# A change to a kernel

A Trainium2 kernel in Tile for eight cores. Each change is traced through the code before it is run; then its result is given, and at the end why.

## The inputs

From the reference program:

~~~python
kernel_name = 'mk_decoder_preln_d1_seqx_r4_21a4c3'
~~~

The reference program's inputs, by name, type and shape, before any split over the cores:

~~~text
x: bfloat16 [16, 256, 512]
ctx_2048: bfloat16 [16, 256, 512]
L0_attn_Wqkv: bfloat16 [1536, 512]
L0_attn_bqkv: bfloat16 [1536]
L0_attn_Wo: bfloat16 [512, 512]
L0_attn_bo: bfloat16 [512]
L0_xattn_ssm_kernel: bfloat16 [32, 512]
L0_xattn_D: bfloat16 [32]
L0_ffn_gate_w: bfloat16 [8, 512]
L0_ffn_w1: bfloat16 [8, 512, 2048]
L0_ffn_b1: bfloat16 [8, 2048]
L0_ffn_w2: bfloat16 [8, 2048, 512]
L0_ffn_b2: bfloat16 [8, 512]
~~~

## The kernel

This version passes the check below.

~~~python
import numpy as np
import ml_dtypes
import concourse.bass as bass
import concourse.tile as tile
from concourse import mybir
BF = mybir.dt.bfloat16
F32 = mybir.dt.float32
U32 = mybir.dt.uint32
ALU = mybir.AluOpType
ACTF = mybir.ActivationFunctionType
AX = mybir.AxisListType
GROUPS = [list(range(8))]
EPS = 1e-5
def input_shard_spec():
    ax = ("core_a", "core_b", "hbm")
    return {"x": (ax, None, None), "ctx_2048": (ax, None, None)}
def _consts():
    ident = np.eye(128, dtype=np.float32)
    q = np.arange(128)[:, None]
    k = np.arange(128)[None, :]
    mask = np.where(k > q, -1e30, 0.0).astype(np.float32)
    rot = np.zeros((128, 128), np.float32)
    for h in range(4):
        for d in range(16):
            rot[h * 32 + d + 16, h * 32 + d] = -1.0
            rot[h * 32 + d, h * 32 + d + 16] = 1.0
    p = np.arange(16, dtype=np.float32)
    theta = np.power(np.float32(10000.0), -(np.float32(2.0) ** p) / np.float32(32)).astype(np.float32)
    pos = np.arange(1, 257, dtype=np.float32)[:, None]
    c = pos * theta
    ang = np.concatenate([c, c], axis=-1)
    cos = np.tile(np.cos(ang).T, (4, 1)).astype(np.float32)
    sin = np.tile(np.sin(ang).T, (4, 1)).astype(np.float32)
    return np.concatenate([ident, mask, rot, cos, sin], axis=1).astype(ml_dtypes.bfloat16)
def _ap(view, dims, extra=0):
    return bass.AP(view.tensor, view.offset + extra, [list(view.ap[0])] + [list(d) for d in dims])
def kernel(tc, ins, outs):
    nc = tc.nc
    x, ctx = ins["x"], ins["ctx_2048"]
    wqkv, bqkv, wo, bo = ins["L0_attn_Wqkv"], ins["L0_attn_bqkv"], ins["L0_attn_Wo"], ins["L0_attn_bo"]
    ssm, dvec = ins["L0_xattn_ssm_kernel"], ins["L0_xattn_D"]
    gate_w, w1, b1, w2, b2 = (ins["L0_ffn_" + n] for n in ("gate_w", "w1", "b1", "w2", "b2"))
    out = outs[0]
    cdram = nc.inline_tensor(_consts(), name="consts_tab")
    iota_dram = nc.inline_tensor(np.tile(np.arange(8, dtype=np.float32), (128, 1)), name="iota_tab")
    pe, dve, act, pool = nc.tensor, nc.vector, nc.scalar, nc.gpsimd
    keep = tc.alloc_tile_pool(name="keep", bufs=1)
    dram = tc.alloc_tile_pool(name="dram", bufs=1, space=bass.MemoryType.DRAM)
    early = tc.alloc_tile_pool(name="early", bufs=1)
    ps_sc = tc.alloc_tile_pool(name="ps_sc", bufs=1, space=bass.MemoryType.PSUM)
    ps_g = tc.alloc_tile_pool(name="ps_g", bufs=4, space=bass.MemoryType.PSUM)
    order = tc.manual_schedule()
    order.__enter__()
    ones = keep.tile([128, 128], BF, name="ones")
    ones_m = keep.tile([128, 128], BF, name="ones_m")
    ones_f = keep.tile([128, 128], F32, name="ones_f")
    epst = keep.tile([128, 1], F32, name="epst")
    xn3 = keep.tile([128, 4, 512], BF, name="xn3")
    warm = xn3[:, 0, :]
    pool.memset(warm, 0.5)
    pool.memset(epst[:], EPS)
    cst = keep.tile([128, 896], BF, name="cst")
    x_sb = keep.tile([128, 4, 512], BF, name="x_sb")
    c_sb = early.tile([128, 4, 512], BF, name="c_sb")
    w_sb = [early.tile([128, 2, 512], BF, name=f"w_sb{i}") for i in range(2)]
    kp = early.tile([32, 640], BF, name="kp")
    d_sb = early.tile([32, 1], BF, name="d_sb")
    pad = dram.tile([32, 640], BF, name="pad")
    G = early.tile([128, 32, 512], BF, name="G")
    bq_sb = keep.tile([128, 12], F32, name="bq_sb")
    bo_sb = early.tile([1, 512], BF, name="bo_sb")
    bop = keep.tile([128, 512], BF, name="bop")
    b1_sb = early.tile([128, 128], BF, name="b1_sb")
    gw_sb = early.tile([8, 512], BF, name="gw_sb")
    iota = keep.tile([128, 8], F32, name="iota")
    xr = x.rearrange("b (u p) d -> p (b u) d", p=128)
    nc.sync.dma_start(out=x_sb[:, 0:2, :], in_=xr[:, 0:2, :])
    nc.scalar.dma_start(out=cst[:, 0:384], in_=cdram[:, 0:384])
    nc.sync.dma_start(out=x_sb[:, 2:4, :], in_=xr[:, 2:4, :])
    for i in range(2):
        nc.sync.dma_start(out=w_sb[i][:], in_=wqkv[512 * i : 512 * i + 256, :].rearrange("(r p) c -> p r c", p=128))
    nc.sync.dma_start(out=c_sb[:], in_=ctx.rearrange("b (u p) d -> p (b u) d", p=128))
    nc.scalar.dma_start(out=cst[:, 384:896], in_=cdram[:, 384:896])
    WT = early.tile([128, 4, 1536], BF, name="WT")
    for c0, c1 in ((256, 512), (768, 1024), (1024, 1536)):
        for ct in range(4):
            nc.sync.dma_start_transpose(out=WT[:, ct, c0:c1], in_=wqkv[c0:c1, ct * 128 : ct * 128 + 128])
    act.preload_act_table_set("natural_log_exp_and_others")
    pool.dma_start(out=kp[:, 128:640], in_=ssm[:, :])
    pool.dma_start(out=d_sb[:], in_=dvec[:].unsqueeze(1))
    pool.dma_start(out=bq_sb[:], in_=bqkv.rearrange("(r p) -> p r", p=128), allow_slow_non_contiguous=True)
    bv_bf = early.tile([128, 4], BF, name="bv_bf")
    pool.memset(kp[:, 0:128], 0.0)
    pool.tensor_tensor(out=kp[:, 128:129], in0=kp[:, 128:129], in1=d_sb[:], op=ALU.add)
    pool.dma_start(out=pad[:], in_=kp[:])
    pool.memset(ones[:], 1.0)
    pool.memset(ones_m[:], 1.0 / 512)
    pool.memset(ones_f[:], 1.0)
    negm = [early.tile([128, 2, 128], BF, name=f"negm{r}") for r in range(3)]
    for r in range(3):
        pool.memset(negm[r][:], 0.0)
    pool.memset(bop[:], 0.0)
    pool.tensor_copy(bv_bf[:], bq_sb[:, 8:12])
    pool.dma_start(out=bo_sb[:], in_=bo[:].unsqueeze(0))
    pool.dma_start(out=b1_sb[:], in_=b1.rearrange("e (f p) -> (e f) p", p=128))
    pool.dma_start(out=gw_sb[:], in_=gate_w[:, :])
    pool.dma_start(out=iota[:], in_=iota_dram[:])
    for i in range(4):
        src = bass.AP(pad.tensor if hasattr(pad, "tensor") else pad, i * 8 * 640 + 1, [[1, 128], [640, 8], [1, 512]])
        nc.sync.dma_start(out=G[:, 8 * i : 8 * i + 8, :], in_=src)
    WoT = early.tile([128, 4, 512], BF, name="WoT")
    for ct in range(4):
        nc.sync.dma_start_transpose(out=WoT[:, ct, :], in_=wo[:, ct * 128 : ct * 128 + 128])
    ident = cst[:, 0:128]
    maskd = cst[:, 128:256]
    rot = cst[:, 256:384]
    cos = _ap(cst[:, 384:640], [[0, 2], [1, 256]])
    sin = _ap(cst[:, 640:896], [[0, 2], [1, 256]])
    def heat(n):
        ps = ps_g.tile([128, 512], F32, name="g")
        for _ in range(n):
            pe.matmul(ps[:], warm[:, 0:128], warm, start=True, stop=True)
    def evac(eng, o, i):
        if eng == "A":
            act.copy(o, i)
        elif eng == "P":
            pool.tensor_copy(o, i)
        else:
            dve.tensor_copy(o, i)
    xnT = early.tile([128, 4, 512], BF, name="xnT")
    mv = early.tile([128, 4, 2], F32, name="mv")
    rs = early.tile([128, 4], F32, name="rs")
    xns = [early.tile([128, 512], BF, name=f"xn{t}") for t in range(4)]
    def ln1_stats(hh):
        for tt in (2 * hh, 2 * hh + 1):
            st = early.tile([128, 6], F32, name="st", bufs=2)
            dve.bn_stats(st[:], x_sb[:, tt, :])
            dve.bn_aggr(mv[:, tt, :], st[:])
        rsl = rs[:, 2 * hh : 2 * hh + 2]
        act.activation(rsl, mv[:, 2 * hh : 2 * hh + 2, 1], ACTF.Ln, bias=epst[:])
        act.activation(rsl, rsl, ACTF.Exp, scale=-0.5)
    def ln1_apply(tt):
        dve.tensor_scalar(xns[tt][:], x_sb[:, tt, :], mv[:, tt, 0:1], rs[:, tt : tt + 1], ALU.subtract, ALU.mult)
    def trans4(src, dst, eng):
        tp = ps_g.tile([128, 4, 128], BF, name="g")
        for ct in range(4):
            pe.transpose(tp[:, ct, :], src(ct), ident)
        evac(eng, dst, tp[:])
    def xtrans(tt, eng):
        trans4(lambda ct: xns[tt][:, ct * 128 : ct * 128 + 128], xnT[:, :, tt * 128 : tt * 128 + 128], eng)
    def wtrans(j, eng):
        trans4(lambda ct: w_sb[j // 4][:, j % 4, ct * 128 : ct * 128 + 128], WT[:, :, j * 128 : j * 128 + 128], eng)
    qkT = [None] * 8
    v3 = lambda t: t[:].rearrange("p (b s) -> p b s", b=2)
    rope = {}
    def proj1(j):
        ps = ps_g.tile([128, 512], F32, name="g")
        for ct in range(4):
            pe.matmul(ps[:], WT[:, ct, j * 128 : j * 128 + 128], xnT[:, ct, :], start=ct == 0, stop=ct == 3)
        qs = early.tile([128, 512], BF, name="qs", bufs=2)
        act.activation(qs[:], ps[:], ACTF.Identity, bias=bq_sb[:, j : j + 1])
        qc = early.tile([128, 512], BF, name="qc", bufs=3)
        pool.tensor_tensor(out=v3(qc), in0=v3(qs), in1=cos, op=ALU.mult)
        qn = early.tile([128, 512], BF, name="qn", bufs=3)
        dve.tensor_tensor(out=v3(qn), in0=v3(qs), in1=sin, op=ALU.mult)
        rope[j] = (qc, qn)
    def proj2(j):
        qc, qn = rope[j]
        ps2 = ps_g.tile([128, 512], F32, name="g")
        pe.matmul(ps2[:], rot, qn[:], start=True, stop=True)
        qt = early.tile([128, 512], BF, name=f"qk{j}")
        dve.tensor_tensor(out=qt[:], in0=ps2[:], in1=qc[:], op=ALU.add)
        qkT[j] = qt
    V = early.tile([128, 4, 512], BF, name="V")
    def vproj(tt, eng):
        ps = ps_g.tile([128, 512], F32, name="g")
        for ct in range(4):
            pe.matmul(ps[:], xnT[:, ct, tt * 128 : tt * 128 + 128], WT[:, ct, 1024:1536], start=ct == 0, stop=ct == 3)
        evac(eng, V[:, tt, :], ps[:])
    ctxT = early.tile([128, 4, 12, 64], BF, name="ctxT")
    crs = [None] * 4
    def crev(tt):
        crs[tt] = early.tile([128, 4, 128], BF, name="cr", bufs=2)
        dve.tensor_copy(crs[tt][:], _ap(c_sb[:, tt, 127:128], [[128, 4], [-1, 128]]))
    def ctrans(tt, eng):
        b, hh = tt // 2, tt % 2
        tp = ps_g.tile([128, 4, 128], BF, name="g")
        for ct in range(4):
            pe.transpose(tp[:, ct, :], crs[tt][:, ct, :], ident)
        o = _ap(ctxT[:, 0, 0, b * 32 + hh * 16 : b * 32 + hh * 16 + 1], [[768, 4], [1, 16], [64, 8]])
        evac(eng, o, tp[:].rearrange("p m (h i) -> p m h i", i=8))
    kv = [None] * 4
    def ctail():
        dve.tensor_copy(ctxT[:, :, 8:12, :], ctxT[:, :, 0:4, :])
    def pairs(mt, eng):
        t = early.tile([128, 2304], BF, name=f"kv{mt}")
        base = ctxT[:, mt, 0, 0:1]
        eng.tensor_tensor(
            out=_ap(t[:, 0:1], [[512, 4], [1, 512]]),
            in0=_ap(base, [[0, 4], [1, 512]]),
            in1=_ap(base, [[64, 4], [1, 512]]),
            op=ALU.mult,
        )
        eng.tensor_tensor(out=t[:, 2048:2304], in0=_ap(base, [[1, 256]]), in1=_ap(base, [[1, 256]], extra=256), op=ALU.mult)
        kv[mt] = t
    Y = keep.tile([128, 4, 2, 2, 576], BF, name="Y")
    def conv(lt, h4, eng):
        ps = ps_g.tile([128, 4, 36, 2], F32, name="g")
        for hi in range(4):
            h = 4 * h4 + hi
            for a in range(lt + 1):
                pe.matmul(
                    ps[:, hi, :, :],
                    G[:, h, (lt - a) * 128 : (lt - a) * 128 + 128],
                    _ap(kv[a][:, h : h + 1], [[64, 36], [32, 2]]),
                    start=a == 0,
                    stop=a == lt,
                )
        o = _ap(Y[:, lt, 0, h4 // 4, 4 * (h4 % 4) : 4 * (h4 % 4) + 1], [[1, 4], [16, 36], [1152, 2]])
        evac(eng, o, ps[:])
    def bo_prep():
        tpb = ps_g.tile([128, 512], F32, name="g")
        for j in range(4):
            pe.matmul(tpb[0:1, :], bv_bf[:, j : j + 1], WoT[:, j, :], start=j == 0, stop=j == 3)
        dve.tensor_tensor(out=bop[0:1, :], in0=tpb[0:1, :], in1=bo_sb[:], op=ALU.add)
    gwT = keep.tile([128, 4, 8], BF, name="gwT")
    b1T = keep.tile([128, 8, 16], F32, name="b1T")
    def gate_prep():
        tp = ps_g.tile([128, 4, 8], BF, name="g")
        for ct in range(4):
            pe.transpose(tp[:, ct, :], gw_sb[:, ct * 128 : ct * 128 + 128], ident[0:8, 0:8])
        dve.tensor_copy(gwT[:], tp[:])
        tp = ps_g.tile([128, 128], BF, name="g")
        pe.transpose(tp[:], b1_sb[:], ident)
        dve.tensor_copy(b1T[:].rearrange("p e f -> p (e f)"), tp[:])
    yT = [early.tile([128, 4, 256], BF, name=f"yT{b}") for b in range(2)]
    rounds = [(b, j) for b in range(2) for j in range(4)]
    def qk(r):
        b, j = rounds[r]
        return qkT[j], qkT[4 + j], b * 256
    def hrows(hf):
        return [slice(64 * hf + 32 * gi, 64 * hf + 32 * gi + 32) for gi in range(2)]
    def s_mm(r, hf):
        qT, kT, t0 = qk(r)
        sc = ps_sc.tile([128, 2, 512], F32, name="s1")
        mm = []
        for gi, pr in enumerate(hrows(hf)):
            mm.append((sc[:, gi, 0:128], qT[pr, t0 : t0 + 128], kT[pr, t0 : t0 + 128], True, False))
        for gi, pr in enumerate(hrows(hf)):
            mm.append((sc[:, gi, 128:384], qT[pr, t0 + 128 : t0 + 256], kT[pr, t0 : t0 + 256], False, False))
        return sc, mm
    def s_post(r, hf, sc):
        for gi in range(2):
            o = _ap(sc[:, gi, 0:128], [[256, 2], [1, 128]])
            pe.matmul(o, ident, _ap(maskd, [[0, 2], [1, 128]]), start=False, stop=True)
        nm = negm[r % 3]
        for u in range(2):
            lo, hi = (0, 128) if u == 0 else (128, 384)
            dve.tensor_reduce(
                out=_ap(nm[:, u, 64 * hf : 64 * hf + 1], [[32, 2]]), in_=sc[:, :, lo:hi], axis=AX.X, op=ALU.max, negate=True
            )
    def st_mm(r, hf):
        qT, kT, t0 = qk(r)
        s2 = ps_sc.tile([128, 2, 512], F32, name="s2")
        mm = []
        for gi, pr in enumerate(hrows(hf)):
            mm.append((s2[:, gi, 0:256], kT[pr, t0 : t0 + 128], qT[pr, t0 : t0 + 256], True, False))
        for gi, pr in enumerate(hrows(hf)):
            mm.append((s2[:, gi, 256:384], kT[pr, t0 + 128 : t0 + 256], qT[pr, t0 + 128 : t0 + 256], False, False))
        return s2, mm
    def st_post(r, hf, s2, mT):
        for gi, pr in enumerate(hrows(hf)):
            pe.matmul(s2[:, gi, 0:256], ones[pr, :], mT[pr, :], start=False, stop=False)
        for gi, pr in enumerate(hrows(hf)):
            pe.matmul(s2[:, gi, 256:384], ones[pr, :], mT[pr, 128:256], start=False, stop=True)
        pt = early.tile([128, 2, 384], BF, name="pt", bufs=4)
        act.activation(pt[:], s2[:, :, 0:384], ACTF.Exp, scale=float(1.0 / np.sqrt(np.float32(32))))
        dv = _ap(pt[:, 0, 0:1], [[384, 2], [256, 2], [1, 128]])
        pool.affine_select(dv, dv, [[0, 2], [0, 2], [1, 128]], ALU.is_ge, 0.0, base=0, channel_multiplier=-1)
        return pt
    def emit(mm):
        for o, l, rr, st, sp in mm:
            pe.matmul(o, l, rr, start=st, stop=sp)
    def s_half(r, hf):
        sc, mm = s_mm(r, hf)
        emit(mm)
        s_post(r, hf, sc)
    def s_st(r, hf, mT):
        if r == 7:
            s2, mm = st_mm(r, 1 - hf)
            emit(mm)
            return st_post(r, 1 - hf, s2, mT)
        sc, ma = s_mm(r + 1, hf)
        s2, mb = st_mm(r, 1 - hf)
        emit(ma[:2] + mb[:2] + ma[2:] + mb[2:])
        pt = st_post(r, 1 - hf, s2, mT)
        s_post(r + 1, hf, sc)
        return pt
    def m_transpose(r):
        tp = ps_g.tile([128, 2, 128], BF, name="g")
        for u in range(2):
            pe.transpose(tp[:, u, :], negm[r % 3][:, u, :], ident)
        mT = early.tile([128, 256], BF, name="mT", bufs=2)
        dve.tensor_copy(mT[:], tp[:].rearrange("p a b -> p (a b)"))
        return mT
    def av(r, PT):
        b, j = rounds[r]
        yp = ps_g.tile([128, 512], F32, name="g")
        for kt in range(2):
            for num in range(2):
                for g in range(4):
                    p = PT[g // 2]
                    rhs = p[:, g % 2, 0:256] if kt == 0 else p[:, g % 2, 256:384]
                    c = 256 * num + (0 if kt == 0 else 128)
                    h0 = (4 * j + g) * 32
                    lhsT = V[:, 2 * b + kt, h0 : h0 + 32] if num == 0 else ones[:, 0:32]
                    pe.matmul(
                        yp[32 * g : 32 * g + 32, c : c + (256 if kt == 0 else 128)],
                        lhsT,
                        rhs,
                        start=(kt == 0 and num == 0),
                        stop=(kt == 1 and num == 1),
                        tile_position=(0, 32 * g),
                    )
        rec = early.tile([128, 256], F32, name="rec", bufs=2)
        act.activation(rec[:], yp[:, 256:512], ACTF.Ln)
        act.activation(rec[:], rec[:], ACTF.Exp, scale=-1.0)
        dve.tensor_tensor(out=yT[b][:, j, :], in0=yp[:, 0:256], in1=rec[:], op=ALU.mult)
    x1T = [keep.tile([128, 4, 256], BF, name=f"x1T{b}") for b in range(2)]
    C = {}
    lg = keep.tile([128, 4, 8], F32, name="lg")
    perm = lambda t: t.rearrange("p l (h i) -> p l i h", i=8)
    def proj_a1(c):
        b, u = c
        ps = ps_g.tile([128, 4, 128], F32, name="g")
        C[c] = {"ps": ps}
        for lt in range(4):
            ls = slice(lt * 128, lt * 128 + 128)
            pe.matmul(ps[:, lt, :], x_sb[:, 2 * b + u, ls], ident, start=lt == 0, stop=False)
            pe.matmul(ps[:, lt, :], bop[:, ls], ones[:], start=False, stop=False)
            for j in range(3):
                pe.matmul(ps[:, lt, :], WoT[:, j, ls], yT[b][:, j, 128 * u : 128 * u + 128], start=False, stop=False)
    def proj_a2(c):
        b, u = c
        for lt in range(4):
            ls = slice(lt * 128, lt * 128 + 128)
            pe.matmul(C[c]["ps"][:, lt, :], WoT[:, 3, ls], yT[b][:, 3, 128 * u : 128 * u + 128], start=False, stop=lt == 3)
    def proj_b1(c):
        d = C[c]
        d["x0"] = keep.tile([128, 4, 128], BF, name="x0T", bufs=4)
        act.copy(d["x0"][:].rearrange("p l (i h) -> p l i h", i=8), perm(d["ps"][:]))
    def proj_b2(c):
        d = C[c]
        d["sq"] = keep.tile([128, 4, 128], BF, name="sq", bufs=3)
        if c[0] == 0:
            act.activation(d["sq"][:], d["x0"][:], ACTF.Square)
        else:
            dve.tensor_tensor(out=d["sq"][:], in0=d["x0"][:], in1=d["x0"][:], op=ALU.mult)
    S = {}
    def ln_s(k, g):
        n = 128 * len(g)
        st = ps_g.tile([128, 2, n], F32, name="g")
        for i, (src, sq) in enumerate(g):
            o = slice(128 * i, 128 * i + 128)
            for lt in range(4):
                pe.matmul(st[:, 0, o], ones_m[:], src[:, lt, :], start=i == 0 and lt == 0, stop=False)
        for i, (src, sq) in enumerate(g):
            o = slice(128 * i, 128 * i + 128)
            for lt in range(4):
                pe.matmul(st[:, 1, o], ones_m[:], sq[:, lt, :], start=False, stop=lt == 3 and i == len(g) - 1)
        S[k] = (st, n)
    def ln_x(k):
        st, n = S[k]
        mb = keep.tile([128, 256], BF, name="mb", bufs=3)
        m2 = keep.tile([128, 256], F32, name="m2", bufs=3)
        rb = keep.tile([128, 256], BF, name="rb", bufs=3)
        act.activation(m2[:, 0:n], st[:, 0, :], ACTF.Square)
        act.copy(mb[:, 0:n], st[:, 0, :])
        dve.scalar_tensor_tensor(out=m2[:, 0:n], in0=st[:, 1, :], scalar=EPS, in1=m2[:, 0:n], op0=ALU.add, op1=ALU.subtract)
        S[k] = (mb, m2, rb, n)
    def ln_y(k):
        mb, m2, rb, n = S[k]
        act.activation(m2[:, 0:n], m2[:, 0:n], ACTF.Ln)
        act.activation(rb[:, 0:n], m2[:, 0:n], ACTF.Exp, scale=-0.5)
    def ln_b(k, i, src, dst):
        mb, m2, rb, n = S[k]
        o = slice(128 * i, 128 * i + 128)
        xc = keep.tile([128, 4, 128], BF, name="xc", bufs=2)
        dve.tensor_tensor(out=xc[:], in0=src, in1=_ap(mb[:, o], [[0, 4], [1, 128]]), op=ALU.subtract)
        dve.tensor_tensor(out=dst, in0=xc[:], in1=_ap(rb[:, o], [[0, 4], [1, 128]]), op=ALU.mult)
    def ln2_s(b):
        ln_s(b, [(C[b, u]["x0"], C[b, u]["sq"]) for u in range(2)])
    def ln2_b(c):
        qx = C[c]["qx"] = keep.tile([128, 4, 192], BF, name="qx", bufs=2)
        ln_b(c[0], c[1], C[c]["x0"][:], qx[:, :, 0:128])
        dve.tensor_copy(qx[:, :, 128:192], qx[:, :, 0:64])
    def xa1(c, n):
        b, u = c
        A = keep.tile([128, 2, 5, 128], BF, name="A", bufs=3)
        B = keep.tile([128, 2, 3, 128], BF, name="B", bufs=3)
        q0 = C[c]["qx"][:, 2 * n, 0:1]
        y0 = Y[:, 2 * n, b, u, 0:1]
        (pool if c[0] == 0 or n == 0 else dve).tensor_tensor(
            out=B[:],
            in0=_ap(y0, [[2304, 2], [128, 3], [1, 128]], extra=128),
            in1=_ap(q0, [[192, 2], [16, 3], [1, 128]], extra=16),
            op=ALU.mult,
        )
        dve.tensor_tensor(
            out=A[:, :, 0:4, :],
            in0=_ap(y0, [[2304, 2], [128, 4], [1, 128]]),
            in1=_ap(q0, [[192, 2], [0, 4], [1, 128]]),
            op=ALU.mult,
        )
        dve.tensor_tensor(
            out=A[:, :, 4, :].rearrange("p l (t x) -> p l t x", t=2),
            in0=_ap(y0, [[2304, 2], [0, 2], [1, 64]], extra=512),
            in1=_ap(q0, [[192, 2], [64, 2], [1, 64]]),
            op=ALU.mult,
        )
        C[c]["AB", n] = (A, B)
    def xa2(c, n):
        A, B = C[c]["AB", n]
        if n == 1:
            C[c]["px"] = ps_g.tile([128, 4, 128], F32, name="g")
        ps = C[c]["px"]
        for q in range(2):
            lt = 2 * n + q
            pe.matmul(ps[:, lt, :], ident, C[c]["x0"][:, lt, :], start=True, stop=False)
            pe.matmul(ps[:, lt, :], ident, A[:, q, 0, :], start=False, stop=False)
            for d in range(1, 5):
                k = 16 * (8 - d)
                pe.matmul(ps[:, lt, 16 * d : 128], ident, A[:, q, d, 0:k], start=False, stop=False)
                pe.matmul(ps[:, lt, 0 : 16 * d], ident, A[:, q, d, k:128], start=False, stop=False)
            for d in range(3):
                pe.matmul(ps[:, lt, :], ident, B[:, q, d, :], start=False, stop=d == 2)
    def xa3(c):
        b, u = c
        o = x1T[b][:, :, 128 * u : 128 * u + 128]
        sq = C[c]["sq3"] = keep.tile([128, 4, 128], BF, name="sq", bufs=3)
        act.copy(perm(o), C[c]["px"][:].rearrange("p l (i h) -> p l i h", i=8))
        if c[0] == 0:
            act.activation(sq[:], o, ACTF.Square)
        else:
            dve.tensor_tensor(out=sq[:], in0=o, in1=o, op=ALU.mult)
    def ln3_s(c):
        b, u = c
        ln_s(c, [(x1T[b][:, :, 128 * u : 128 * u + 128], C[c]["sq3"])])
    def ln3_b(c):
        b, u = c
        tt = 2 * b + u
        ln_b(c, 0, x1T[b][:, :, 128 * u : 128 * u + 128], xn3[:, :, 128 * tt : 128 * tt + 128])
    def logits(c):
        tt = 2 * c[0] + c[1]
        ps = ps_g.tile([128, 8], F32, name="g")
        for lt in range(4):
            pe.matmul(ps[:], xn3[:, lt, tt * 128 : tt * 128 + 128], gwT[:, lt, :], start=lt == 0, stop=lt == 3)
        dve.tensor_copy(lg[:, tt, :], ps[:])
    heat(8)
    ln1_stats(0)
    ln1_stats(1)
    wtrans(0, "A")
    wtrans(1, "A")
    ln1_apply(0)
    ln1_apply(1)
    xtrans(0, "A")
    xtrans(1, "A")
    ln1_apply(2)
    ln1_apply(3)
    wtrans(4, "D")
    xtrans(2, "D")
    xtrans(3, "A")
    wtrans(5, "D")
    proj1(0)
    crev(0)
    crev(1)
    proj1(4)
    ctrans(0, "D")
    proj2(0)
    ctrans(1, "D")
    proj1(1)
    crev(2)
    crev(3)
    proj2(4)
    order.__exit__(None, None, None)
    order = tc.manual_schedule(engines={mybir.EngineType.PE, mybir.EngineType.SP, mybir.EngineType.Pool})
    order.__enter__()
    L = lambda f, *a: (lambda: f(*a))
    convs = [L(conv, lt, h4, "DAAA"[(lt + h4) % 4]) for h4 in range(8) for lt in range(4)]
    cv = iter(convs)
    K = lambda n: [next(cv) for _ in range(n)]
    lead = [L(s_half, 0, 0), L(proj1, 5), L(ctrans, 2, "D"), L(ctrans, 3, "A"), L(ctail), L(s_half, 0, 1), L(pairs, 3, pool)]
    lead += [L(proj2, 1), L(proj1, 2), L(proj2, 5), L(pairs, 0, dve), L(vproj, 0, "A"), L(proj1, 6)]
    c00, c01, c10, c11 = (0, 0), (0, 1), (1, 0), (1, 1)
    fills = [
        [[L(vproj, 1, "A")], [L(proj2, 2), L(vproj, 2, "A")], [L(proj2, 6), L(pairs, 1, dve)], [L(proj1, 3)]],
        [[L(proj1, 7)], [L(proj2, 3), L(vproj, 3, "A")], [L(proj2, 7), L(pairs, 2, dve)], K(2)],
        [K(1), K(3), K(1), K(2)],
        [K(1), K(3), [], K(1) + [L(bo_prep), L(gate_prep)]],
        [K(1), K(3), [], [L(f, c) for c in (c00, c01) for f in (proj_a1, proj_a2, proj_b1, proj_b2)]],
        [[L(ln2_s, 0), L(ln_x, 0)], K(2) + [L(ln_y, 0)], K(1) + [L(ln2_b, c00)], [L(xa1, c00, 1), L(xa1, c00, 0)] + K(2)],
        [K(1) + [L(ln2_b, c01)], [L(xa2, c00, 1), L(xa2, c00, 0)], K(1), [L(xa3, c00)] + K(1)],
        [K(1), [L(ln3_s, c00), L(ln_x, c00)] + K(1), [L(ln_y, c00)] + K(1), K(1)],
    ]
    tailc = list(cv)
    Q = [lead]
    for f in Q[0]:
        f()
    pend = None
    for r in range(8):
        f0, f1, f2, f3 = fills[r]
        mT = m_transpose(r)
        for f in f0:
            f()
        p1 = s_st(r, 0, mT)
        for f in f1:
            f()
        p0 = s_st(r, 1, mT)
        pts = [p0, p1]
        for f in f2:
            f()
        if pend is not None:
            av(*pend)
        for f in f3:
            f()
        pend = (r, pts)
    av(*pend)
    for f in tailc[:3]:
        f()
    proj_a1(c10)
    for f in tailc[3:]:
        f()
    proj_a1(c11)
    proj_a2(c10)
    proj_b1(c10)
    proj_a2(c11)
    proj_b1(c11)
    xa1(c01, 1)
    proj_b2(c10)
    xa1(c01, 0)
    proj_b2(c11)
    xa2(c01, 1)
    ln2_s(1)
    ln_x(1)
    xa2(c01, 0)
    ln_y(1)
    ln2_b(c10)
    xa3(c01)
    xa1(c10, 1)
    xa1(c10, 0)
    ln3_s(c01)
    xa2(c10, 1)
    ln2_b(c11)
    xa1(c11, 1)
    ln_x(c01)
    ln3_b(c00)
    xa1(c11, 0)
    logits(c00)
    ln_y(c01)
    xa2(c10, 0)
    xa3(c10)
    xa2(c11, 1)
    ln3_s(c10)
    ln_x(c10)
    ln_y(c10)
    ln3_b(c01)
    xa2(c11, 0)
    xa3(c11)
    ln3_b(c10)
    logits(c01)
    ln3_s(c11)
    ln_x(c11)
    ln_y(c11)
    logits(c10)
    lsum = keep.tile([128, 8], F32, name="lsum")
    dve.tensor_reduce(out=lsum[:], in_=lg[:, 0:3, :].rearrange("p t e -> p e t"), axis=AX.X, op=ALU.add)
    ln3_b(c11)
    logits(c11)
    ps = ps_g.tile([128, 8], F32, name="g")
    pe.matmul(ps[:], ones_f[:], lsum[:], start=True, stop=False)
    pe.matmul(ps[:], ones_f[:], lg[:, 3, :], start=False, stop=True)
    part = keep.tile([128, 8], F32, name="part")
    dve.tensor_copy(part[:], ps[:])
    allp = keep.tile([128, 8, 8], F32, name="allp")
    with tc.collective(replica_groups=GROUPS, shared_outs=[allp[:]], sems=1) as cc:
        (recv,) = cc.sems
        inc = cc.remote_dma_broadcast_einops(allp[:], part[:], remote_sem=recv, repeat="R p f -> S p R f")
        cc.wait_inc(recv, inc, acquire=[allp[:]])
    tot = keep.tile([128, 8], F32, name="tot")
    dve.tensor_reduce(out=tot[:], in_=allp[:].rearrange("p r e -> p e r"), axis=AX.X, op=ALU.add)
    mx = keep.tile([128, 8], F32, name="mx")
    ix = keep.tile([128, 8], U32, name="ix")
    dve.max(out=mx[:], in_=tot[:])
    dve.max_index(out=ix[:], in_max=mx[:], in_values=tot[:])
    early.release()
    ffn = tc.alloc_tile_pool(name="ffn", bufs=1, reuse_waits="tile")
    W1 = [ffn.tile([128, 4, 2048], BF, name=f"W1_{e}") for e in range(2)]
    W2 = [ffn.tile([128, 16, 512], BF, name=f"W2_{e}") for e in range(2)]
    hT = [ffn.tile([128, 16, 512], BF, name=f"hT{e}") for e in range(2)]
    b2s = ffn.tile([128, 2, 512], BF, name="b2s")
    es = [nc.sync.value_load(ix[0:1, k : k + 1], min_val=0, max_val=7) for k in range(2)]
    for k in range(2):
        src = w1[bass.ds(es[k], 1), :, :].rearrange("o (c p) f -> p (o c) f", p=128)
        cs = (0, 256, 512, 1024, 1536, 2048) if k == 0 else (0, 1024, 2048)
        for c0, c1 in zip(cs, cs[1:]):
            nc.sync.dma_start(out=W1[k][:, :, c0:c1], in_=src[:, :, c0:c1])
    for k in range(2):
        src = w2[bass.ds(es[k], 1), :, :].rearrange("o (f p) d -> p (o f) d", p=128)
        for c in range(4):
            nc.sync.dma_start(out=W2[k][:, 4 * c : 4 * c + 4, :], in_=src[:, 4 * c : 4 * c + 4, :])
    for k in range(2):
        nc.sync.dma_start(out=b2s[:, k, :], in_=b2[bass.ds(es[k], 1), :].to_broadcast([128, 512]))
    ixf = keep.tile([128, 8], F32, name="ixf")
    dve.tensor_copy(ixf[:], ix[:])
    lsel = []
    b1s = []
    for k in range(2):
        oh = keep.tile([128, 8], F32, name=f"oh{k}")
        dve.tensor_scalar(oh[:], iota[:], ixf[:, k : k + 1], None, ALU.is_equal)
        t = keep.tile([128, 16, 8], F32, name=f"b1m{k}")
        dve.tensor_tensor(out=t[:], in0=b1T[:].rearrange("p e f -> p f e"), in1=_ap(oh[:], [[0, 16], [1, 8]]), op=ALU.mult)
        bs = keep.tile([128, 16], F32, name=f"b1s{k}")
        dve.tensor_reduce(out=bs[:], in_=t[:], axis=AX.X, op=ALU.add)
        b1s.append(bs)
        t2 = keep.tile([128, 4, 8], F32, name=f"lgm{k}")
        dve.tensor_tensor(out=t2[:], in0=lg[:], in1=_ap(oh[:], [[0, 4], [1, 8]]), op=ALU.mult)
        ls_ = keep.tile([128, 4], F32, name=f"ls{k}")
        dve.tensor_reduce(out=ls_[:], in_=t2[:], axis=AX.X, op=ALU.add)
        lsel.append(ls_)
    ld = keep.tile([128, 4], F32, name="ld")
    dve.tensor_tensor(out=ld[:], in0=lsel[0][:], in1=lsel[1][:], op=ALU.subtract)
    th = keep.tile([128, 4], F32, name="th")
    act.activation(th[:], ld[:], ACTF.Tanh, scale=0.5)
    rw = keep.tile([128, 2, 4], F32, name="rw")
    dve.tensor_scalar(rw[:, 0, :], th[:], 0.5, 0.5, ALU.mult, ALU.add)
    dve.tensor_scalar(rw[:, 1, :], th[:], -0.5, 0.5, ALU.mult, ALU.add)
    heat(14)
    for e in range(2):
        for ft in range(16):
            ps = ps_g.tile([128, 512], F32, name="g")
            for kt in range(4):
                pe.matmul(ps[:], W1[e][:, kt, ft * 128 : ft * 128 + 128], xn3[:, kt, :], start=kt == 0, stop=kt == 3)
            act.activation(hT[e][:, ft, :], ps[:], ACTF.Gelu_apprx_tanh, bias=b1s[e][:, ft : ft + 1])
    res = []
    for tt in range(4):
        b, u = tt // 2, tt % 2
        tp = ps_g.tile([128, 4, 128], BF, name="g")
        for lt in range(4):
            pe.transpose(tp[:, lt, :], x1T[b][:, lt, u * 128 : u * 128 + 128], ident)
        r = ffn.tile([128, 512], F32, name="res", bufs=2)
        r2 = ffn.tile([128, 512], F32, name=f"resb{tt}")
        dve.scalar_tensor_tensor(
            out=r[:], in0=b2s[:, 0, :], scalar=rw[:, 0, tt : tt + 1], in1=tp[:].rearrange("p a b -> p (a b)"), op0=ALU.mult, op1=ALU.add
        )
        dve.scalar_tensor_tensor(
            out=r2[:], in0=b2s[:, 1, :], scalar=rw[:, 1, tt : tt + 1], in1=r[:], op0=ALU.mult, op1=ALU.add
        )
        res.append(r2)
    ov = out.rearrange("(r b) (u p) d -> b u p r d", b=2, u=2)
    for tt in range(4):
        b, u = tt // 2, tt % 2
        cols = [(0, 512)] if tt < 3 else [(0, 256), (256, 512)]
        ps = ps_g.tile([128, 512], F32, name="g")
        for ft in range(16):
            pe.matmul(ps[:], hT[0][:, ft, tt * 128 : tt * 128 + 128], W2[0][:, ft, :], start=ft == 0, stop=ft == 15)
        mid = ffn.tile([128, 512], F32, name="mid", bufs=1)
        dve.scalar_tensor_tensor(out=mid[:], in0=ps[:], scalar=rw[:, 0, tt : tt + 1], in1=res[tt][:], op0=ALU.mult, op1=ALU.add)
        for c0, c1 in cols:
            w = c1 - c0
            ps = ps_g.tile([128, 512], F32, name="g")
            for ft in range(16):
                pe.matmul(ps[:, 0:w], hT[1][:, ft, tt * 128 : tt * 128 + 128], W2[1][:, ft, c0:c1], start=ft == 0, stop=ft == 15)
            fin = ffn.tile([128, w], BF, name=f"fin{tt}_{c0}")
            dve.scalar_tensor_tensor(
                out=fin[:], in0=ps[:, 0:w], scalar=rw[:, 1, tt : tt + 1], in1=mid[:, c0:c1], op0=ALU.mult, op1=ALU.add
            )
            every = ffn.tile([128, 8, w], BF, name=f"every{w}", bufs=2)
            with tc.collective(replica_groups=GROUPS, shared_outs=[every[:]], sems=1) as cc:
                (recv,) = cc.sems
                inc = cc.remote_dma_broadcast_einops(every[:], fin[:], remote_sem=recv, repeat="R p f -> S p R f")
                cc.wait_inc(recv, inc, acquire=[every[:]])
            nc.sync.dma_start(out=ov[b, u][:, :, c0:c1], in_=every[:])
    order.__exit__(None, None, None)
    ffn.release()
    ps_g.release()
    ps_sc.release()
    dram.release()
    keep.release()
~~~

## The check

Each version is built for the chip and then run in the instruction-level simulator with its race detector on. The run must end, and the outputs must be finite and agree with the reference within bounds. A version can fail by a data race, a semaphore race, a deadlock, NaN or inf, wrong values, a read of memory that it has not written, or a refusal by the build. The simulator fills memory that was never written with NaN and refuses most reads of bytes that still belong to an earlier tile. Tile gives a tile its slot at its first write; tiles of one tag take their slots in the order in which the code first writes them, while other ready work may be reordered; a deadlock over slots is found when the kernel is built. The race detector takes semaphore waits and drains, with what follows from them, as order. Queue order serves between TensorE's matmuls and transposes, except in the row-tile case below; on another engine it does not order a compute instruction's write after an earlier compute instruction's read, whatever the distance. It also counts as data races, when nothing orders them, two engines on one PSUM bank and 32-partition quadrant, reads included; two matmuls from different row tiles of one tiling mode into one bank and quadrant; and two Pool instructions in which different Q7 cores both read or both write the same 16 partitions, the cores being counted from each operand's start partition. A wait on an engine's compute instruction covers its earlier compute instructions. Most reads of SBUF or PSUM bytes last written under another tensor's name are refused, padding included.

## Change 1, to the kernel above

~~~diff
--- before.py
+++ after.py
@@ -375,8 +375,8 @@
         m2 = keep.tile([128, 256], F32, name="m2", bufs=3)
         rb = keep.tile([128, 256], BF, name="rb", bufs=3)
         act.activation(m2[:, 0:n], st[:, 0, :], ACTF.Square)
-        act.copy(mb[:, 0:n], st[:, 0, :])
         dve.scalar_tensor_tensor(out=m2[:, 0:n], in0=st[:, 1, :], scalar=EPS, in1=m2[:, 0:n], op0=ALU.add, op1=ALU.subtract)
+        dve.tensor_copy(mb[:, 0:n], st[:, 0, :])
         S[k] = (mb, m2, rb, n)
     def ln_y(k):
         mb, m2, rb, n = S[k]
@@ -472,16 +472,16 @@
     xtrans(3, "A")
     wtrans(5, "D")
     proj1(0)
+    proj1(4)
     crev(0)
     crev(1)
-    proj1(4)
+    proj2(0)
     ctrans(0, "D")
-    proj2(0)
+    proj1(1)
+    proj2(4)
     ctrans(1, "D")
-    proj1(1)
     crev(2)
     crev(3)
-    proj2(4)
     order.__exit__(None, None, None)
     order = tc.manual_schedule(engines={mybir.EngineType.PE, mybir.EngineType.SP, mybir.EngineType.Pool})
     order.__enter__()
@@ -499,10 +499,10 @@
         [K(1), K(3), [], K(1) + [L(bo_prep), L(gate_prep)]],
         [K(1), K(3), [], [L(f, c) for c in (c00, c01) for f in (proj_a1, proj_a2, proj_b1, proj_b2)]],
         [[L(ln2_s, 0), L(ln_x, 0)], K(2) + [L(ln_y, 0)], K(1) + [L(ln2_b, c00)], [L(xa1, c00, 1), L(xa1, c00, 0)] + K(2)],
-        [K(1) + [L(ln2_b, c01)], [L(xa2, c00, 1), L(xa2, c00, 0)], K(1), [L(xa3, c00)] + K(1)],
-        [K(1), [L(ln3_s, c00), L(ln_x, c00)] + K(1), [L(ln_y, c00)] + K(1), K(1)],
+        [K(1) + [L(ln2_b, c01)], [L(xa2, c00, 1)] + K(1), K(1) + [L(xa2, c00, 0), L(xa3, c00)], K(2)],
+        [K(2) + [L(ln3_s, c00), L(ln_x, c00)], K(2) + [L(ln_y, c00)], [L(xa1, c01, 1), L(xa1, c01, 0), L(ln3_b, c00)], [L(proj_a1, c10), L(proj_a1, c11)]],
     ]
-    tailc = list(cv)
+    assert next(cv, None) is None
     Q = [lead]
     for f in Q[0]:
         f()
@@ -525,51 +525,42 @@
             f()
         pend = (r, pts)
     av(*pend)
-    for f in tailc[:3]:
-        f()
-    proj_a1(c10)
-    for f in tailc[3:]:
-        f()
-    proj_a1(c11)
+    xa2(c01, 1)
     proj_a2(c10)
     proj_b1(c10)
     proj_a2(c11)
     proj_b1(c11)
-    xa1(c01, 1)
     proj_b2(c10)
-    xa1(c01, 0)
     proj_b2(c11)
-    xa2(c01, 1)
+    xa2(c01, 0)
     ln2_s(1)
     ln_x(1)
-    xa2(c01, 0)
     ln_y(1)
     ln2_b(c10)
-    xa3(c01)
     xa1(c10, 1)
     xa1(c10, 0)
+    xa3(c01)
+    ln2_b(c11)
     ln3_s(c01)
     xa2(c10, 1)
-    ln2_b(c11)
     xa1(c11, 1)
     ln_x(c01)
-    ln3_b(c00)
-    xa1(c11, 0)
-    logits(c00)
     ln_y(c01)
     xa2(c10, 0)
     xa3(c10)
+    xa1(c11, 0)
     xa2(c11, 1)
+    logits(c00)
+    xa2(c11, 0)
+    xa3(c11)
     ln3_s(c10)
     ln_x(c10)
     ln_y(c10)
     ln3_b(c01)
-    xa2(c11, 0)
-    xa3(c11)
-    ln3_b(c10)
     logits(c01)
     ln3_s(c11)
     ln_x(c11)
+    ln3_b(c10)
     ln_y(c11)
     logits(c10)
     lsum = keep.tile([128, 8], F32, name="lsum")
@@ -598,8 +589,9 @@
     W2 = [ffn.tile([128, 16, 512], BF, name=f"W2_{e}") for e in range(2)]
     hT = [ffn.tile([128, 16, 512], BF, name=f"hT{e}") for e in range(2)]
     b2s = ffn.tile([128, 2, 512], BF, name="b2s")
-    es = [nc.sync.value_load(ix[0:1, k : k + 1], min_val=0, max_val=7) for k in range(2)]
+    es = []
     for k in range(2):
+        es.append(nc.sync.value_load(ix[0:1, k : k + 1], min_val=0, max_val=7))
         src = w1[bass.ds(es[k], 1), :, :].rearrange("o (c p) f -> p (o c) f", p=128)
         cs = (0, 256, 512, 1024, 1536, 2048) if k == 0 else (0, 1024, 2048)
         for c0, c1 in zip(cs, cs[1:]):
@@ -657,29 +649,33 @@
         )
         res.append(r2)
     ov = out.rearrange("(r b) (u p) d -> b u p r d", b=2, u=2)
-    for tt in range(4):
-        b, u = tt // 2, tt % 2
-        cols = [(0, 512)] if tt < 3 else [(0, 256), (256, 512)]
+    def y0(tt):
         ps = ps_g.tile([128, 512], F32, name="g")
         for ft in range(16):
             pe.matmul(ps[:], hT[0][:, ft, tt * 128 : tt * 128 + 128], W2[0][:, ft, :], start=ft == 0, stop=ft == 15)
         mid = ffn.tile([128, 512], F32, name="mid", bufs=1)
         dve.scalar_tensor_tensor(out=mid[:], in0=ps[:], scalar=rw[:, 0, tt : tt + 1], in1=res[tt][:], op0=ALU.mult, op1=ALU.add)
-        for c0, c1 in cols:
-            w = c1 - c0
-            ps = ps_g.tile([128, 512], F32, name="g")
-            for ft in range(16):
-                pe.matmul(ps[:, 0:w], hT[1][:, ft, tt * 128 : tt * 128 + 128], W2[1][:, ft, c0:c1], start=ft == 0, stop=ft == 15)
-            fin = ffn.tile([128, w], BF, name=f"fin{tt}_{c0}")
-            dve.scalar_tensor_tensor(
-                out=fin[:], in0=ps[:, 0:w], scalar=rw[:, 1, tt : tt + 1], in1=mid[:, c0:c1], op0=ALU.mult, op1=ALU.add
-            )
-            every = ffn.tile([128, 8, w], BF, name=f"every{w}", bufs=2)
-            with tc.collective(replica_groups=GROUPS, shared_outs=[every[:]], sems=1) as cc:
-                (recv,) = cc.sems
-                inc = cc.remote_dma_broadcast_einops(every[:], fin[:], remote_sem=recv, repeat="R p f -> S p R f")
-                cc.wait_inc(recv, inc, acquire=[every[:]])
-            nc.sync.dma_start(out=ov[b, u][:, :, c0:c1], in_=every[:])
+        return mid
+    def y1(tt, mid, c0, c1):
+        w = c1 - c0
+        ps = ps_g.tile([128, 512], F32, name="g")
+        for ft in range(16):
+            pe.matmul(ps[:, 0:w], hT[1][:, ft, tt * 128 : tt * 128 + 128], W2[1][:, ft, c0:c1], start=ft == 0, stop=ft == 15)
+        fin = ffn.tile([128, w], BF, name=f"fin{tt}_{c0}")
+        dve.scalar_tensor_tensor(
+            out=fin[:], in0=ps[:, 0:w], scalar=rw[:, 1, tt : tt + 1], in1=mid[:, c0:c1], op0=ALU.mult, op1=ALU.add
+        )
+        return fin
+    for tt in range(4):
+        mid = y0(tt)
+        cols = [(0, 512)] if tt < 3 else [(0, 256), (256, 512)]
+        ev = [ffn.tile([128, 8, c1 - c0], BF, name=f"every{len(cols)}", bufs=2) for c0, c1 in cols]
+        with tc.collective(replica_groups=GROUPS, shared_outs=[e[:] for e in ev], sems=len(cols)) as cc:
+            for (c0, c1), e, sem in zip(cols, ev, cc.sems):
+                fin = y1(tt, mid, c0, c1)
+                inc = cc.remote_dma_broadcast_einops(e[:], fin[:], remote_sem=sem, repeat="R p f -> S p R f")
+                cc.wait_inc(sem, inc, acquire=[e[:]])
+                nc.sync.dma_start(out=ov[tt // 2, tt % 2][:, :, c0:c1], in_=e[:])
     order.__exit__(None, None, None)
     ffn.release()
     ps_g.release()
~~~

### Trace

1. The hunks in order.
- `ln_x`: `act.copy(mb…)` becomes `dve.tensor_copy(mb…)` after the `scalar_tensor_tensor`; it touches tag `mb` and the `st` bank.
- Opening order: `proj1(4)`, `crev`, `proj2(0)`, `ctrans`, `proj1(1)` and `proj2(4)` move; tags `g`, `qs`, `qc`, `qn`, `cr`.
- `fills[6]` and `fills[7]`: conv counts change; `xa2`, `xa3(c00)`, `ln3_s(c00)`, `ln_x(c00)`, `ln_y(c00)`, `xa1(c01)`, `ln3_b(c00)` and `proj_a1(c10/c11)` move; tags `g`, `A`, `B`, `sq`, `mb`, `m2`, `rb`, `xc`.
- `tailc` becomes an assert.
- Tail order changes; same tags plus `qx`.
- The second `value_load` moves after the `W1[0]` loads.
- The output loop is split into `y0`/`y1`; one collective per `tt`, two semaphores at `tt`=3, tags `every1`/`every2`, with compute and the output DMA inside the block.

2. `ln_x`. ACT reads `st[:, 0, :]` and writes `m2`; DVE reads `st[:, 1, :]` and `m2`; then DVE reads `st[:, 0, :]` into bf16 SBUF. VectorE may read PSUM, and each DVE instruction has one PSUM tensor input. Does ACT collide with DVE in the bank? The Trainium skill's PSUM page counts reads against reads as a collision, but the DVE `scalar_tensor_tensor` depends on ACT through `m2`, and the copy touches the same tracked bank tile, which Tile serializes between engines. `mb` has the same consumers as before, so the hunk closes.

3. Opening order, every engine manual. PE: proj1(0), proj1(4), rot(0), transpose cr0, proj1(1), rot(4), transpose cr1. ACT: qs0, qs4, qs1. DVE: qn0, qn4, crev0, crev1, add0, evac0, qn1, add4, evac1, crev2, crev3. Pool: qc0, qc4, qc1.
- `cr` has 2 slots: crev(2) needs ctrans(0) finished and crev(3) needs ctrans(1). Both evacuations stand earlier on DVE, and the PE transposes wait on crev0 and crev1.
- `qs` has 2 slots: qs1 takes the slot of qs0 after qc0 and qn0, both earlier.
- `qc`/`qn` have 3 slots for 0, 4, 1; proj1(5) then reuses those of 0, whose readers, rot(0) and add0, are earlier.
- `g`: the fifth tile (proj1(1)) needs proj1(0)'s bank, which ACT frees with qs0. There is no cycle.
- The lead's `s_half(0, 0)` finds `qkT[0]` and `qkT[4]` set, and `ctrans` 2 and 3 find `crs` set.

4. Does the assert hold? `convs` has 8·4 = 32 entries. K totals: `fills[1]` 2; `fills[2]` 1+3+1+2 = 7 (9); `fills[3]` 1+3+1 = 5 (14); `fills[4]` 1+3 = 4 (18); `fills[5]` 2+1+2 = 5 (23); `fills[6]` 1+1+1+2 = 5 (28); `fills[7]` 2+2 = 4 (32). No `next` overruns and the assert sees None.

5. Does `xa1(c01, …)` in `fills[7]` f2 read an unwritten `Y`? It reads u=1, written by convs 16 to 31 (`h4 // 4` = 1). f0 and f1 emit the last four before f2. `qx` for c01 comes from `ln2_b(c01)` in `fills[6]` f0. For c00, u=0 needs convs 0 to 15, done before `fills[5]` f3. The reads are covered.

6. `A`/`B`, 3 slots, first writes: (c00,1) s0, (c00,0) s1, (c01,1) s2, (c01,0) s0, (c10,1) s1, (c10,0) s2, (c11,1) s0, (c11,0) s1.
- (c01,0) needs `xa2(c00,1)`, in round 6 f1.
- (c10,1) needs `xa2(c00,0)`, round 6 f2.
- (c10,0) needs `xa2(c01,1)`, the first line after the final `av`.
- (c11,1) needs `xa2(c01,0)`, earlier.
- (c11,0) needs `xa2(c10,1)`, two blocks earlier in the new tail.
Each freeing PE read precedes any PE wait on the new tile, so Pool and PE do not circle.

7. `sq`, 3 slots: b2(c00) s0, b2(c01) s1, xa3(c00) s2, b2(c10) s0, b2(c11) s1, xa3(c01) s2, xa3(c10) s0, xa3(c11) s1. xa3(c01) needs `ln3_s(c00)`, round 7 f0; the last two need `ln2_s(1)`, earlier on PE. `qx`, 2 slots: c10 needs xa1(c00), c11 needs xa1(c01); both are earlier.

8. `m2`/`mb`/`rb`, 3 slots: 0, c00, 1, c01, c10, c11.
- c01 takes the slot of 0, last read by `ln2_b(c01)`, round 6.
- c10 takes that of c00, last read by `ln3_b(c00)`, now in round 7 f2.
- c11 takes that of 1, last read by `ln2_b(c11)`, before `ln3_s(c01)`.
`rb` is first written in `ln_y`, in the same key order. `ln3_b(c10)` stands after `ln_x(c10)` and `ln_y(c10)`, so `S[c10]` is the four-element tuple and its `rb` is written.

9. `ps_g`, 4 banks, is the tight spot. In round 7 f3 `proj_a1(c10)` and `proj_a1(c11)` hold two banks; `av(7)` takes the third and `xa2(c01, 1)` the fourth. Does anything need a fifth before a release? `proj_a2(c10)` needs no new bank; it waits for `yT[1][:, 3, :]`, produced from `yp` by ACT and DVE, which need no PE work. `proj_b1(c10)` and `proj_b1(c11)` then free two. `ln2_s(1)` meets at most the c01 `px`. Later, in code order, a `px` meets at most one `st` or one `logits` bank. In round 6 the c00 `px` lives across a conv, the half-round and another conv, at most two or three banks. There is no slot deadlock.

10. Does `proj_a1` in f3 read unwritten `yT`? It reads j = 0, 1, 2 of b=1; `av(6)`, with `rounds[6]` = (1, 2), stands just before f3. j=3 is left to `proj_a2` after `av(7)`.

11. Do the split groups clear each other's bits? `proj_a1` sets `start` only at lt 0 and keeps its own bank until `proj_a2`. In `xa2`, each lt starts after the previous lt's group has finished, so clearing the bank's bits costs no sum. The Trainium skill's PSUM page says `first_mm` clears bits, not data. This closes for lt 2, 3, then 0, 1.

12. Final logits: `lsum` takes `lg[:, 0:3, :]`, written by c00, c01 and c10 before it; c11 follows as `lg[:, 3, :]`. `ln3_b(c00)` precedes `logits(c00)`. The early write into `xn3[:, :, 0:128]` follows `heat(8)`, a tracked read, and `heat(14)` comes after it.

13. `value_load`: `es[0]` is loaded before the `W1[0]` slices and `es[1]` before the `W1[1]` slices; `W2` and `b2s` use both afterwards. `ix` is a `keep` tile never rewritten.

14. Output loop. tt=0..2: one `[128, 8, 512]` tile under `every1`, 8192 bytes × 2. tt=3: two `[128, 8, 256]` tiles under `every2`, 4096 × 2. The bytes equal those of `every512`/`every256`. tt=2 reuses the slot of tt=0 after its output DMA, a tracked accessor. At tt=3 both tiles fit both slots, and `zip` gives each its own semaphore, so one send cannot meet the other's wait.

15. Can compute inside the block deadlock? At tt=3 the order is fin0, send0, wait0, store0, fin1, send1, wait1. If send1 queues behind wait0, every core has already issued send0, so wait0 is met. `y1` depends only on `hT`, `W2`, `mid` and a PSUM bank, none of them on a peer inside the same collective. `mid` has one buffer; both `y1` calls read it before the next `y0`. The store follows `cc.wait_inc(…, acquire=[e[:]])` for that same `e`. How the ready signal is placed is not judged.

16. The riskiest new accesses are the four simultaneous `g` banks after `av(7)`, closed by `proj_a2(c10)` taking no new bank before `proj_b1(c10)`, and the work inside the collective, closed by a separate semaphore and acquire per tile. No fault was found; the residue is the unseen collective machinery. The forecast is a pass.

Verdict before the run: it passes the check (chance of passing: 82 in 100).

### Result

The version passed the check.

## Why change 1 passed

A near version read memory that it had not written, or went out of bounds:

~~~text
concourse.bass_interp.WorkerFailure: Worker process crashed during simulation: 1 (exit code 1), 2 (exit code 1), 3 (exit code 1), 4 (exit code 1), 5 (exit code 1), 6 (exit code 1), 7 (exit code 1), 8 (exit code 1)
Worker 1 raised RuntimeError: Attempt to read data for sbuf tensor yT1_197 (id: 44) accessed memory that's uninitialized
(The other workers' errors are in this exception's `raised`, and on stderr.)
~~~

From that version to this one:

~~~diff
--- before.py
+++ after.py
@@ -500,8 +500,8 @@
         [K(1), K(3), [], [L(f, c) for c in (c00, c01) for f in (proj_a1, proj_a2, proj_b1, proj_b2)]],
         [[L(ln2_s, 0), L(ln_x, 0)], K(2) + [L(ln_y, 0)], K(1) + [L(ln2_b, c00)], [L(xa1, c00, 1), L(xa1, c00, 0)] + K(2)],
-        [K(1) + [L(ln2_b, c01)], [L(xa2, c00, 1), L(xa2, c00, 0)], K(1), [L(xa3, c00)] + K(1)],
-        [K(1), [L(ln3_s, c00), L(ln_x, c00)] + K(1), [L(ln_y, c00), L(proj_a1, c10)], [L(proj_a1, c11)] + K(1)],
+        [K(1) + [L(ln2_b, c01)], [L(xa2, c00, 1)] + K(1), K(1) + [L(xa2, c00, 0), L(xa3, c00)], K(2)],
+        [K(2) + [L(ln3_s, c00), L(ln_x, c00)], K(2) + [L(ln_y, c00)], [L(xa1, c01, 1), L(xa1, c01, 0), L(ln3_b, c00)], [L(proj_a1, c10), L(proj_a1, c11)]],
     ]
-    tailc = list(cv)
+    assert next(cv, None) is None
     Q = [lead]
     for f in Q[0]:
@@ -526,6 +526,5 @@
         pend = (r, pts)
     av(*pend)
-    for f in tailc[:2]:
-        f()
+    xa2(c01, 1)
     proj_a2(c10)
     proj_b1(c10)
@@ -534,21 +533,16 @@
     proj_b2(c10)
     proj_b2(c11)
-    for f in tailc[2:]:
-        f()
+    xa2(c01, 0)
     ln2_s(1)
     ln_x(1)
-    xa1(c01, 1)
-    xa1(c01, 0)
     ln_y(1)
-    xa2(c01, 1)
     ln2_b(c10)
-    xa2(c01, 0)
     xa1(c10, 1)
     xa1(c10, 0)
+    xa3(c01)
     ln2_b(c11)
-    xa3(c01)
+    ln3_s(c01)
     xa2(c10, 1)
     xa1(c11, 1)
-    ln3_s(c01)
     ln_x(c01)
     ln_y(c01)
@@ -557,4 +551,5 @@
     xa1(c11, 0)
     xa2(c11, 1)
+    logits(c00)
     xa2(c11, 0)
     xa3(c11)
@@ -562,7 +557,5 @@
     ln_x(c10)
     ln_y(c10)
-    ln3_b(c00)
     ln3_b(c01)
-    logits(c00)
     logits(c01)
     ln3_s(c11)
~~~

Rounds 1 to 7 each run `f2`, then `av(*pend)` for the previous round, then `f3`. `proj_a1` reads `yT[b][:, j, …]` for `j in range(3)`. `rounds[4]` to `rounds[7]` are batch 1 with j = 0 to 3, so `yT[1]` j=2 is written only by `av(6)`, which runs in round 7 between `f2` and `f3`.

The near version put `L(proj_a1, c10)` in round 7's `f2`. TensorE order is manual there, so its matmul on j=2 stood ahead of `av(6)`. Only j=0 and j=1 had been written, by `av(4)` and `av(5)`. The message names `yT1_197` as uninitialized, and that read of memory never written was refused. The instruction is not named, but only `proj_a1` and `proj_a2` read `yT`, `proj_a1(c11)` stood after `av(6)` and both `proj_a2` calls on batch 1 after `av(7)`, which leaves the j=2 read of `proj_a1(c10)`.

This version moves `proj_a1(c10)` into `f3`, where `proj_a1(c11)` already stood: `[L(proj_a1, c10), L(proj_a1, c11)]`, after `av(6)`. The j=3 read stays in `proj_a2`, after the closing `av(*pend)`. The deciding order comes from the code, the refusal from the check and message.

The conv reshuffle holds as well: the K counts use all 32 entries, which the new assert requires.

On a chip. No chip run of this version is shown, and a pass in the simulator leaves that open.

The trace in hindsight. The forecast was right. Step 10 decided it: `proj_a1` reads j = 0, 1, 2 and `av(6)` stands just before `f3`. Step 16 ranked four `g` banks and the collective as riskiest, while the near run broke at step 10's place.

Step 6 is loose at "two blocks earlier in the new tail": `xa2(c10, 1)` is six calls before `xa1(c11, 0)`; the slot argument stands. Step 15 is false in listing "send0, wait0, store0, fin1" as an executed order: `cc.wait_inc` executes nothing by default, and later accesses of the acquired `e` wait, so send1, which uses the other tile, never queues behind it. Its list of what `y1` depends on also leaves out `rw`, which is computed before the output loop and waits on no peer in it, so the argument stands.

Step 15 left unjudged how the ready signal is placed; the pass settles that doubt for the simulator. K counts, slots and bytes recount correctly.

To carry over. When a matmul group is hoisted into a software-pipelined loop whose producer runs one round late, list every index the group reads and check that the producer of the last one is emitted before that fill position, not merely in the same round.
